# A change to a kernel

A Trainium2 kernel in raw Bass. Each change is traced through the code before it is run; then its result is given, and at the end why.

## The inputs

From the reference program:

~~~python
kernel_name = 'mk_hybrid_d1_jaxref_r8_3d8558'
~~~

The reference program's inputs, by name, type and shape:

~~~text
L0_attn_a_x: float32 [2, 2048, 128]
L0_attn_a_wq: float32 [1, 128, 128]
L0_attn_a_wk: float32 [1, 128, 128]
L0_attn_a_wv: float32 [1, 128, 128]
L0_attn_a_wo: float32 [1, 128, 128]
L0_attn_b_Wq: float32 [128, 1024]
L0_attn_b_Wk: float32 [128, 1024]
L0_attn_b_Wv: float32 [128, 1024]
L0_attn_b_Wf: float32 [128, 1024]
L0_attn_b_Wb: float32 [128, 16]
L0_attn_b_A_log: float32 [16]
L0_attn_b_dt_bias: float32 [1024]
L0_attn_b_Wg: float32 [128, 1024]
L0_attn_b_bg: float32 [1024]
L0_attn_b_Wo: float32 [1024, 128]
L0_attn_b_norm_w: float32 [64]
L0_ffn_W_r: float32 [128, 128]
L0_ffn_W_k: float32 [128, 128]
L0_ffn_W_v: float32 [128, 128]
L0_ffn_mu_r: float32 [128]
L0_ffn_mu_k: float32 [128]
~~~

## The kernel

This version passes the check below. Parts that the changes do not touch are left out, as marked.

~~~python
from contextlib import ExitStack
import numpy as np
import concourse.bass as bass
from concourse import mybir
F32 = mybir.dt.float32
F32R = mybir.dt.float32r
ALU = mybir.AluOpType
ACT = mybir.ActivationFunctionType
AX = mybir.AxisListType
P = 128
B, T, C = 2, 2048, 128
NT = T // P
GT = 4
G = GT * P
NG = T // G
H, D = 16, 64
HD = H * D
NP = H // 2
# ... lines 19 to 24 left out
C_IDENT, C_LAG, C_STRICT, C_NEG, C_TPOS = (k * P for k in range(5))
C_LEFT = 5 * P
C_WIDTH = 5 * P + 1
# ... lines 28 to 42 left out
        self.X, self.tiles, self.xn = X, tiles, xn
# ... lines 44 to 51 left out
    def tile(self, g, j):
        return self.X[:, bass.ds(g.b * NT + g.n * self.tiles + j, 1), :]
# ... lines 54 to 86 left out
    def tile(self, g, j):
        return self.X[:, bass.ds(j * NT + g.m, 1), :]
def qkv_phase(nc, io, X, const, qk_hi, qk_lo, V):
    ctx = ExitStack()
    with ctx:
        sb = lambda name, shape, dt=F32: ctx.enter_context(nc.sbuf_tensor("qkv_" + name, shape, dt))
        sem = lambda name: ctx.enter_context(nc.semaphore("qkv_" + name))
        psum = lambda name: ctx.enter_context(nc.psum_tensor("qkv_" + name, [P, G], F32))
# ... lines 95 to 123 left out
        GROUPS = B * NG
# ... lines 125 to 134 left out
        def exists(g):
            return not isinstance(g.m, int) or 0 <= g.m < GROUPS
# ... lines 137 to 278 left out
        def _(eng):
            eng.wait_ge(loaded_const, 16)
            eng.wait_ge(loaded_w, 16)
            def turn(g):
# ... lines 283 to 313 left out
def attention_phase(nc, io, X, const, qk_hi, qk_lo, V, w5_hi, w5_lo, ffn_weights, tables):
    ctx = ExitStack()
    with ctx:
        sb = lambda name, shape, dt=F32: ctx.enter_context(nc.sbuf_tensor("at_" + name, shape, dt))
        sem = lambda name: ctx.enter_context(nc.semaphore("at_" + name))
# ... lines 319 to 321 left out
        PARTS = 10
        WIDTH = 5 * HD // (B * PARTS)
# ... lines 324 to 334 left out
        s_ps = ctx.enter_context(nc.psum_tensor("at_s_ps", [P, T], F32))
        t_ps = [ctx.enter_context(nc.psum_tensor(f"at_t_ps{k}", [P, G], F32)) for k in range(2)]
        o_ps = [ctx.enter_context(nc.psum_tensor(f"at_o_ps{k}", [P, G], F32)) for k in range(2)]
# ... lines 338 to 347 left out
        o_full, total_step, o_ready = sem("o_full"), sem("total_step"), sem("o_ready")
# ... lines 349 to 376 left out
        def ring(b, job):
# ... lines 378 to 406 left out
        def _(eng):
            def bring_q(b, n):
# ... lines 409 to 414 left out
                at = b * T + n * P
                eng.tensor_copy(q_hi[:, n % 2, :], qk_hi[:, bass.ds(at, P)]).then_inc(q_here, 1)
                eng.tensor_copy(q_lo[:, n % 2, :], qk_lo[:, bass.ds(at, P)]).then_inc(q_here, 1)
            def split_w5(b, k):
                eng.wait_ge(w5_loaded[k % 2], 16 * (b * (PARTS // 2) + k // 2 + 1))
                part = bass.ds((b * PARTS + k) * WIDTH, WIDTH)
# ... lines 421 to 432 left out
        def _(eng):
# ... lines 434 to 436 left out
            def scores(b, n):
                N = b * NT + n
                eng.wait_ge(q_here, 2 * N + 2)
                for j in scored(n):
                    k = bank(n, j)
                    used = max([BLK[m] + i + 1 for k_, m, i in USES if k_ == k and m < n], default=0)
                    eng.wait_ge(exp_ready, b * BLK[NT] + used + CREDIT)
                    width = G if j < n // GT else max(2 * P, (n % GT + 1) * P)
                    at = (B + b) * T + j * G
                    out = s_ps[:, k * G:k * G + width]
                    k_hi, k_lo = qk_hi[:, bass.ds(at, width)], qk_lo[:, bass.ds(at, width)]
                    eng.matmul(out, q_hi[:, n % 2, :], k_hi, start=True, stop=False)
                    eng.matmul(out, q_lo[:, n % 2, :], k_hi, start=False, stop=False)
                    eng.matmul(out, q_hi[:, n % 2, :], k_lo, start=False, stop=True).then_inc(s_full[k], 1)
# ... lines 451 to 454 left out
            def transposes(b, n, j):
                N = b * NT + n
                eng.wait_ge(exp_ready, b * BLK[NT] + BLK[n] + j + 1 + CREDIT)
                bank, full = wait_bank(b, ("probs", n, j))
# ... lines 459 to 478 left out
            def turn_o(b, n):
                eng.wait_ge(o_ready, b * NT + n + 1 + CREDIT)
                bank, full = wait_bank(b, ("oT", n, 0))
                eng.transpose(bank[:, 0:P], o_n[:, n % 2, :], ident).then_inc(full, 1)
            def project_o(b, n):
                k, before = ring(b, ("oT", n, 0))
                eng.wait_ge(t_read[k], before + 1 + CREDIT)
                bank, full = wait_bank(b, ("wo", n, 0))
# ... lines 487 to 509 left out
        def _(eng):
# ... lines 511 to 536 left out
            def residual(b, n):
                k, before = ring(b, ("wo", n, 0))
                eng.wait_ge(t_full[k], before + 1)
                xt = X[:, bass.ds(b * NT + n, 1), :]
                eng.tensor_tensor(xt, t_ps[k][:, 0:P].rearrange("p (t c) -> p t c", t=1), xt, ALU.add).then_inc(t_read[k], 1)
# ... lines 542 to 562 left out
        def _(eng):
            def exponentials(b, n):
# ... lines 565 to 569 left out
                else:
                    eng.wait_ge(o_full, b * NT + CREDIT)
                for j in range(blocks(n)):
                    k, width = bank(n, j), min(G, (n + 1) * P - j * G)
                    eng.activation(probs[:, n % 2, j * G:j * G + width], s_ps[:, k * G:k * G + width], ACT.Exp, bias=ntop[:, n % 2, 1:2],
                                   scale=1.0 / C, accum_out=psums[:, n % 2, j:j + 1]).then_inc(exp_ready, 1)
            def scale_o(b, n):
                N = b * NT + n
                eng.wait_ge(o_full, N + 1 + CREDIT)
                eng.wait_ge(total_step, 2 * N + 2)
                eng.activation(o_n[:, n % 2, :], o_ps[n % 2][:, 0:P], ACT.Copy, scale=total[:, n % 2, 1:2]).then_inc(o_ready, 1)
# ... lines 581 to 592 left out
class FfnWeights:
# ... lines 594 to 608 left out
    def vector(self, eng):
        w, mu, rest, wk, wr = self.w, self.mu, self.rest, self.wk, self.wr
        eng.wait_ge(self.loaded, 32)
        eng.tensor_scalar(rest[:, :], mu[:, :], -1.0, 1.0, ALU.mult, ALU.add).then_inc(self.rest_ready, 1)
        eng.tensor_scalar(wk[:, 0, :], w[:, 1, :], mu[:, 1:2], None, ALU.mult).then_inc(self.scaled, 1)
        eng.wait_ge(self.rest_ready, 1)
        eng.tensor_scalar(wk[:, 1, :], w[:, 1, :], rest[:, 1:2], None, ALU.mult).then_inc(self.scaled, 1)
        eng.tensor_scalar(wr[:, 0, :], w[:, 0, :], mu[:, 0:1], None, ALU.mult).then_inc(self.scaled, 1)
        eng.tensor_scalar(wr[:, 1, :], w[:, 0, :], rest[:, 0:1], None, ALU.mult).then_inc(self.scaled, 1)
        eng.tensor_scalar(self.wv[:, :], w[:, 2, :], 0.5, None, ALU.mult).then_inc(self.scaled, 1)
    def scalar(self, eng):
        eng.wait_ge(self.scaled, 2)
        eng.activation(self.wk_hi[:, :, :], self.wk[:, :, :], ACT.Copy).then_inc(self.wk_hi_ready, 1)
# ... lines 622 to 625 left out
def ffn_phase(nc, X, const, weights, norm, name, out=None, tables=None, next_norm=None):
# ... lines 627 to 629 left out
    with ctx:
        sb = lambda what, shape, dt=F32: ctx.enter_context(nc.sbuf_tensor(name + what, shape, dt))
        sem = lambda what: ctx.enter_context(nc.semaphore(name + what))
        psum = lambda what: ctx.enter_context(nc.psum_tensor(name + what, [P, G], F32))
# ... lines 634 to 645 left out
        o_ps = [psum(f"o_ps{b}") for b in range(2)]
# ... lines 647 to 650 left out
        GROUPS = B * NG
# ... lines 652 to 661 left out
        def exists(g):
            return not isinstance(g.m, int) or 0 <= g.m < GROUPS
# ... lines 664 to 703 left out
        def _(eng):
# ... lines 705 to 709 left out
            def output(g):
                eng.wait_ge(r_ready, g.count(1, AHEAD + 1))
                eng.wait_ge(o_full, g.count(1, AHEAD + 1))
                eng.scalar_tensor_tensor(gated[:, g.b, :], r_tanh[:, g.b, :], 1.0, o_ps[g.b][:, :], ALU.add, ALU.mult).then_inc(gated_ready, 1)
                eng.wait_ge(gated_ready, g.count(1, AHEAD + 1))
                eng.tensor_tensor(tokens(g), gated[:, g.b, :].rearrange("p (t c) -> p t c", t=GT), tokens(g), ALU.add).then_inc(x_ready, 1)
# ... lines 716 to 732 left out
        def _(eng):
# ... lines 734 to 736 left out
            def copy_x(g):
                eng.wait_ge(xt_full, g.count(1, 1))
                if late(g):
                    eng.wait_ge(k_full, g.count(1, -1))
                    eng.wait_ge(r_full, g.count(1, -1))
                    eng.activation(xT[:, g.b, 0:1], xT[:, g.b, G:G + 1], ACT.Copy).then_inc(carried, 1)
                    eng.wait_ge(carried, g.count(1, -1))
                eng.activation(xT[:, g.b, 1:1 + G], xt_ps[g.b][:, :], ACT.Copy).then_inc(xt_ready, 1)
                eng.wait_ge(xt_ready, g.count(1, 1))
                eng.activation(x_hi[:, g.b, :], xT[:, g.b, :], ACT.Copy).then_inc(hi_ready, 1)
            def tanh(g):
                eng.wait_ge(r_full, g.count(1, 1))
                eng.wait_ge(gated_ready, g.count(1, AHEAD - 1))
                eng.activation(r_tanh[:, g.b, :], r_ps[g.b][:, :], ACT.Tanh, scale=0.5).then_inc(r_ready, 1)
            def square(g):
# ... lines 752 to 754 left out
                eng.wait_ge(o_full, g.count(1, AHEAD - 1))
                eng.activation(k_act[:, g.b, :], k_pos[:, g.b, :], ACT.Square).then_inc(k_act_ready, 1)
            def slot(g):
# ... lines 758 to 762 left out
                if tables is not None and isinstance(g.m, int):
                    if g.m < 2:
                        tables.scalar_heads(eng, range(g.m * H // 2, (g.m + 1) * H // 2))
                    elif GROUPS - 2 <= g.m < GROUPS:
                        half = g.m - (GROUPS - 2)
# ... lines 768 to 772 left out
        def _(eng):
            eng.sem_inc(o_full, AHEAD)
            def turn(g):
# ... lines 776 to 790 left out
            def receptance(g):
                eng.wait_ge(xt_ready, g.count(1, 1))
                eng.wait_ge(r_ready, g.count(1, AHEAD - 1))
                for j in range(GT):
                    ps = r_ps[g.b][:, j * P:(j + 1) * P]
# ... lines 796 to 798 left out
            def values(g):
# ... lines 800 to 803 left out
                mm.then_inc(o_full, 1)
            def slot(g):
                if exists(g):
                    turn(g)
                if exists(g.later(-1)):
                    receptance(g.later(-1))
                if exists(g.later(-2)):
                    values(g.later(-2))
                if exists(g.later(-1)):
                    keys(g.later(-1))
            run_slots(eng, slot)
# ... lines 815 to 823 stand in the diff
        return dst, w5[:, k * HALF:(k + 1) * HALF]
    base, odd, part = PROJ.index((kind, 0)) * G, half, k % 2
    src = w5[:, base + part * G:base + (part + 1) * G].rearrange("c (j o d) -> c j o d", j=4, o=2)
    return dst.rearrange("c (j d) -> c j d", j=4), src[:, :, odd, :]
class Ring:
    def __init__(self, jobs, has, steps, banks):
        self.banks = banks
        self.place = {}
        had = [0] * banks
        for m in steps:
            for job in jobs:
                if has(m, job):
                    bank = len(self.place) % banks
                    self.place[m, job] = bank, had[bank]
                    had[bank] += 1
    def turn(self, m, job):
        return self.place[m, job]
class LinearTables:
    def __init__(self, io, const, sb, sem):
# ... lines 843 to 848 stand in the diff
            "cleared", "ones_set"))
    def make_room(self, sb):
        self.w_beta = sb("lt_w_beta", [P, H])
        self.w_out = sb("lt_w_out", [P, NP, P])
# ... lines 853 to 860 stand in the diff
        self.ones = sb("lt_ones", [P, B * H])
        self.zeros = sb("lt_zeros", [P, B, H])
        self.pick = sb("lt_pick", [P, 4, 32])
        self.spread = sb("lt_spread", [P, NP, P], F32R)
        self.parts = sb("lt_parts", [P, B, P], F32R)
        self.state = sb("lt_state", [P, B, NP, D])
    def sync_rates(self, eng):
        src = self.io["a_log"].rearrange("(o n) -> o n", o=1).broadcast_to([P, H])
        eng.dma_start(self.rate[:, :], src).then_inc(self.rates_loaded, 16)
        for half in range(2):
            src = self.io["a_log_pairs"][half:half + 1, :].broadcast_to([D, NP])
            eng.dma_start(self.rate_col[half * D:(half + 1) * D, :], src).then_inc(self.rates_loaded, 16)
    LOADS = 15
    def sync(self, eng):
        io, loaded = self.io, self.loaded
        for half in range(2):
            rows = slice(half * D, (half + 1) * D)
            for odd in range(2):
                chunks = slice(odd * NP // 2, (odd + 1) * NP // 2)
                for row, where in (("dt_bias", self.bias_f), ("bg", self.bias_g)):
                    src = io[row].rearrange("(i h o d) -> d h o i", h=2, o=2, d=D)
                    eng.dma_start(where[rows, chunks], src[:, half, odd, :], allow_slow_non_contiguous=True).then_inc(loaded, 16)
                src = io["w_out"].rearrange("(i h o d) m -> d h o i m", h=2, o=2, d=D)
                eng.dma_start(self.w_out[rows, chunks, :], src[:, half, odd, :, :]).then_inc(loaded, 16)
            src = io["norm_w"].rearrange("(d o) -> d o", o=1)
            eng.dma_start(self.norm_w[rows, :], src).then_inc(loaded, 16)
        eng.dma_start(self.w_beta[:, :], io["wb"]).then_inc(loaded, 16)
    def scalar_rates(self, eng):
# ... lines 889 to 912 stand in the diff
        eng.memset(self.parts[:, :, :].bitcast(F32), 0.0).then_inc(self.cleared, 1)
        eng.memset(self.spread[:, :, :].bitcast(F32), 0.0).then_inc(self.cleared, 1)
        eng.memset(self.zeros[:, :, :], 0.0).then_inc(self.cleared, 1)
        eng.memset(self.mhalf[:, :], -0.5).then_inc(self.cleared, 1)
        eng.memset(self.ones[:, :], 1.0).then_inc(self.cleared, 1)
        eng.memset(self.state[:, :, :, :], 0.0).then_inc(self.cleared, 1)
    def gpsimd_selectors(self, eng):
        eng.wait_ge(self.cleared, 7)
        for r in range(2):
            for low in range(2):
                rows = slice(low * D, (low + 1) * D)
                eng.memset(self.pick[rows, r, 2 * low + r:2 * low + r + 1], 1.0).then_inc(self.ones_set, 1)
                eng.memset(self.pick[rows, 2 + r, 2 * r + low:2 * r + low + 1], 1.0).then_inc(self.ones_set, 1)
        eng.wait_ge(self.ones_set, 8)
        for odd in range(2):
            parts = [self.const[0:32, C_IDENT + at:C_IDENT + at + H].rearrange("p (i r) -> p i r", r=4)[:, :, 2 * odd:2 * odd + 2]
                     .unsqueeze(3).broadcast_to([32, 4, 2, D]) for at in (0, H)]
            where = self.spread[0:32, 4 * odd:4 * odd + 4, :].rearrange("p i (h e) -> p i h e", h=2)
            eng.tensor_tensor(where, parts[0], parts[1], ALU.add).then_inc(self.ones_set, 1)
        eng.wait_ge(self.ones_set, 10)
    def vector(self, eng):
        eng.wait_ge(self.loaded, 16 * self.LOADS)
        eng.tensor_scalar(self.w_out[:, :, :], self.w_out[:, :, :], self.norm_w[:, 0:1], 4.0, ALU.mult, ALU.mult).then_inc(self.w_ready, 1)
        eng.tensor_scalar(self.bias_f[:, :], self.bias_f[:, :], -0.5, None, ALU.mult).then_inc(self.w_ready, 1)
        eng.tensor_scalar(self.bias_g[:, :], self.bias_g[:, :], 0.5, None, ALU.mult).then_inc(self.w_ready, 1)
def linear_phase(nc, X, const, w5_hi, w5_lo, tables, norm, next_norm):
    ctx = ExitStack()
    with ctx:
        sb = lambda what, shape, dt=F32: ctx.enter_context(nc.sbuf_tensor("la_" + what, shape, dt))
        sem = lambda what: ctx.enter_context(nc.semaphore("la_" + what))
        psum = lambda what: ctx.enter_context(nc.psum_tensor("la_" + what, [P, G], F32))
        w_beta, w_out, bias_f, bias_g = tables.w_beta, tables.w_out, tables.bias_f, tables.bias_g
        decay, decay_q, decay_k, decay_s = tables.decay, tables.decay_q, tables.decay_k, tables.decay_s
        mhalf, ones, zeros, pick, spread = tables.mhalf, tables.ones, tables.zeros, tables.pick, tables.spread
        parts, state = tables.parts, tables.state
        ident = const[:, C_IDENT:C_IDENT + P]
        xn = norm.xn
        xT = sb("xT", [P, W])
        x_hi = sb("x_hi", [P, 2, W], F32R)
        x_lo = sb("x_lo", [P, 2, W], F32R)
        k = sb("k", [P, 2, B, HD])
        v = sb("v", [P, 2, B, HD])
        qT = sb("qT", [P, NP, W])
        f = sb("f", [P, NP, W])
# ... lines 957 to 963 stand in the diff
        sq_k = next_norm.xn[:, :, :].rearrange("p b g -> p (b g)")
        ssk = sb("ssk", [P, B * H])
        beta = sb("beta", [P, B * H])
        coef = sb("coef", [P, B * H])
        ssq = sb("ssq", [P, W])
        total = sb("total", [P, W])
# ... lines 970 to 981 stand in the diff
        def has(m, job):
            if job == "xt":
                return exists(m + 2)
            if job in ("su", "sT", "sB", "y", "yt") or job[0] == "b" and job != "be":
# ... lines 986 to 997 stand in the diff
                eng.wait_ge(read[bank], before)
            return bank
        def written(eng, m, job):
            bank, before = ring.turn(m, job)
            eng.wait_ge(full[bank], before + 1)
            return bank
# ... lines 1004 to 1011 stand in the diff
            return ap.unsqueeze(2).broadcast_to([P, H, D])
        def two(bank):
            return ps[bank][:, :].rearrange("p (r t) -> p r t", r=2)
        def four(where):
            return where[:, :].rearrange("p (r t) -> p r t", r=4)
        block = ctx.enter_context(nc.Block())
        @block.tensor
        def _(eng):
            def turn_x(n):
                bank = free(eng, n - 2, "xt")
# ... lines 1022 to 1024 left out
                mm.then_inc(full[bank], 1)
            def betas(n):
# ... lines 1027 to 1030 left out
                mm.then_inc(full[bank], 1)
# ... lines 1032 to 1036 left out
            def by_token(m, job):
                n, b, half = m + 1, int(job[1]) // 2, int(job[1]) % 2
# ... lines 1039 to 1041 left out
                at = (AT_K if job[0] == "k" else AT_V) + half * G
                three(ps[bank][:, :], (x_hi[:, n % 2, tile(b)], x_lo[:, n % 2, tile(b)]),
                      (w5_hi[:, at:at + G], w5_lo[:, at:at + G])).then_inc(full[bank], 1)
            def by_feature(m, job):
                n = m + 1 if job[0] == "q" else m
                bank = free(eng, m, job)
                for r in range(2):
                    at = {"q": AT_Q, "f": AT_F, "g": AT_G}[job[0]] + (2 * int(job[1]) + r) * P
                    mm = three(ps[bank][:, r * W:(r + 1) * W], (w5_hi[:, at:at + P], w5_lo[:, at:at + P]),
                               (x_hi[:, n % 2, :], x_lo[:, n % 2, :]))
                mm.then_inc(full[bank], 1)
            def turn_k(m, j):
                taken(eng, m, f"k{j}")
                b, half = j // 2, j % 2
                bank = free(eng, m, f"kT{j}")
                for r in range(4):
# ... lines 1058 to 1104 stand in the diff
                    if m == 0:
                        eng.wait_ge(tables.ones_set, 10)
                    eng.wait_ge(s["qsq_ready"], 2 * (m + 1))
                else:
                    eng.wait_ge(s["usq_ready"], B * m)
                for r in range(2):
                    for quad in range(4):
                        chunk = 2 * quad + r if job == "sq" else 4 * r + quad
                        mm = eng.matmul(ps[bank][32 * quad:32 * (quad + 1), 0:W], pick[:, r if job == "sq" else 2 + r, :],
                                        sq[:, chunk, :], start=(r == 0), stop=(r == 1))
                mm.then_inc(full[bank], 1)
            def turn_totals(m):
# ... lines 1117 to 1120 left out
                mm.then_inc(full[bank], 1)
            def turn_scales(m):
                eng.wait_ge(s["scale_step"], 3 * m)
# ... lines 1124 to 1126 left out
                mm.then_inc(full[bank], 1)
            def spread_scales(m, j):
# ... lines 1129 to 1133 left out
                mm.then_inc(full[bank], 1)
            def project_out(m):
# ... lines 1136 to 1140 left out
                mm.then_inc(full[bank], 1)
            def turn_y(m):
                taken(eng, m, "y")
                bank = free(eng, m, "yt")
                for b in range(B):
                    mm = eng.transpose(ps[bank][:, tile(b)], yT[:, tile(b)], ident)
                mm.then_inc(full[bank], 1)
            def step(m):
                prv, now, nxt = exists(m - 1), exists(m), exists(m + 1)
                if now:
                    by_feature(m, "f0")
# ... lines 1152 to 1158 stand in the diff
                    by_feature(m, "f1")
                if nxt:
                    by_token(m, "k0")
# ... lines 1162 to 1168 stand in the diff
                if now:
                    by_feature(m, "f3")
                if nxt:
                    turn_k(m, 0)
                    by_token(m, "v0")
                    turn_k(m, 1)
                if now:
                    sum_squares(m, "sq")
                    by_feature(m, "g0")
                if nxt:
                    by_token(m, "k2")
# ... lines 1180 to 1183 left out
                if prv:
                    turn_scales(m)
                if now:
                    by_feature(m, "g2")
                if prv:
                    spread_scales(m, 0)
                    spread_scales(m, 1)
                if now:
                    by_feature(m, "g3")
                if prv:
                    spread_scales(m, 2)
                    spread_scales(m, 3)
                if nxt:
                    by_token(m, "v1")
# ... lines 1198 to 1240 stand in the diff
                    eng.tensor_tensor(sq[:, part, :], qT[:, part, :], qT[:, part, :], ALU.mult).then_inc(s["qsq_ready"], 1)
            def guard_q(m):
                bank = written(eng, m, "sq")
                eng.tensor_scalar(ssq[:, :], ps[bank][:, 0:W], L2_EPS ** 2, 256 * RMS_EPS, ALU.max, ALU.mult).then_inc(read[bank], 1)
            def add_totals(m):
                taken(eng, m - 1, "sq")
                bank = written(eng, m, "su")
                eng.tensor_tensor(total[:, :], ps[bank][:, 0:W], ssq[:, :], ALU.add).then_inc(read[bank], 1)
            def gather_totals(m):
                bank = written(eng, m, "sT")
                rows = ps[bank][:, 0:W].rearrange("p (q r) -> p q r", r=32)
                eng.tensor_copy(scale[:, :, :].rearrange("p b (j r) -> p (b j) r", r=4), rows[:, :, 0:4]).then_inc(read[bank], 1)
            def scale_u(m, j):
                eng.wait_ge(s["ug_ready"], B * m)
                bank = written(eng, m, f"b{j}")
                part = u[:, 2 * j:2 * j + 2, :]
                eng.tensor_tensor(part, two(bank), part, ALU.mult).then_inc(read[bank], 1)
            def sum_k(n, b):
# ... lines 1259 to 1261 left out
                eng.tensor_reduce(ssk[:, b * H:(b + 1) * H], by_head(sq_k), AX.X, ALU.add).then_inc(s["ksq_summed"], 1)
            def guard_k(n):
                eng.wait_ge(s["ksq_summed"], B * (n + 1))
                eng.tensor_scalar(ssk[:, :], ssk[:, :], L2_EPS ** 2, 4.0, ALU.max, ALU.mult).then_inc(s["ssk_ready"], 1)
            def gate_o(m, b):
                eng.wait_ge(s["o_full"], B * m + b + 1)
                taken(eng, m, "f3")
                if b == 0 and m > 0:
                    written(eng, m, "y")
                for odd in range(2):
                    part = slice(odd * NP // 2, (odd + 1) * NP // 2)
                    eng.scalar_tensor_tensor(u[:, part, tile(b)], f[:, part, tile(b)], 1.0, four(o_ps[odd]),
                                             ALU.add, ALU.mult).then_inc(s["u_ready"], 1)
            def gate_u(m, b):
                taken(eng, m, "g3")
# ... lines 1277 to 1287 stand in the diff
                ys = ps[bank][:, 0:W].rearrange("p (b t c) -> p b t c", b=B, t=1)
                eng.tensor_tensor(xs, ys, xs, ALU.add).then_inc(read[bank], 1)
            def normalize(n):
                written(eng, n - 4, "xt")
                norm.normalize(eng, Tile(0, n))
# ... lines 1293 to 1305 stand in the diff
                if now:
                    guard_q(m)
                if nxt:
                    sum_k(m + 1, 0)
                if prv:
                    for j in range(4):
                        scale_u(m, j)
                if nxt:
# ... lines 1314 to 1336 stand in the diff
        def _(eng):
# ... lines 1338 to 1344 stand in the diff
            def silu_q(m, j):
                if j == 0 and exists(m):
                    eng.wait_ge(s["qd_ready"], B * (m + 1))
                    eng.wait_ge(s["qsq_ready"], 2 * (m + 1))
                bank = written(eng, m, f"q{j}")
                eng.activation(qT[:, 2 * j:2 * j + 2, :], two(bank), ACT.Silu).then_inc(read[bank], 1)
            def gates(m, kind, j):
                where, bias = (f, bias_f) if kind == "f" else (gate, bias_g)
                if j == 0 and m > 0:
                    if kind == "f":
                        eng.wait_ge(s["u_ready"], 2 * B * m)
                    else:
                        eng.wait_ge(s["ug_ready"], B * m)
# ... lines 1358 to 1361 left out
                act.then_inc(read[bank], 1)
            def copy_kT(m, j):
                b, half = j // 2, j % 2
                bank = written(eng, m, f"kT{j}")
                eng.activation(kT[:, b, 4 * half:4 * half + 4, :], four(ps[bank]), ACT.Copy).then_inc(read[bank], 1)
            def copy_scales(m):
                bank = written(eng, m, "sB")
                eng.activation(scT[:, :], ps[bank][:, 0:W], ACT.Copy).then_inc(read[bank], 1)
            def copy_y(m):
                bank = written(eng, m, "y")
                eng.activation(yT[:, :], ps[bank][:, 0:W], ACT.Copy).then_inc(read[bank], 1)
            def copy_x(n):
# ... lines 1374 to 1377 left out
                eng.activation(xT[:, :], ps[bank][:, 0:W], ACT.Copy).then_inc(s["xt_ready"], 1)
                eng.activation(x_hi[:, n % 2, :], ps[bank][:, 0:W], ACT.Copy).then_inc(read[bank], 1)
            def beta_tanh(n):
# ... lines 1381 to 1383 left out
                eng.activation(beta[:, :], ps[bank][:, 0:B * H], ACT.Tanh, scale=0.5).then_inc(read[bank], 1)
# ... lines 1385 to 1389 left out
            def square_u(m, b):
                eng.wait_ge(s["u_ready"], 2 * (B * m + b + 1))
                if b == 0:
                    written(eng, m, "sq")
                eng.activation(sq[:, :, tile(b)], u[:, :, tile(b)], ACT.Square).then_inc(s["usq_ready"], 1)
            def step(m):
                prv, now, nxt = exists(m - 1), exists(m), exists(m + 1)
# ... lines 1397 to 1452 left out
        def _(eng):
# ... lines 1454 to 1459 left out
            def coefficients(n):
                taken(eng, n - 1, "be")
                eng.tensor_tensor(beta[:, :], beta[:, :], ones[:, :], ALU.add).then_inc(s["coef_step"], 1)
                eng.wait_ge(s["ssk_ready"], n + 1)
                if n > 0:
                    eng.wait_ge(s["vb_ready"], B * n)
                eng.tensor_tensor(coef[:, :], ssk[:, :], mhalf[:, :], ALU.pow).then_inc(s["coef_step"], 1)
                eng.wait_ge(s["coef_step"], 3 * n + 2)
                eng.tensor_tensor(coef[:, :], coef[:, :], beta[:, :], ALU.mult).then_inc(s["coef_step"], 1)
            def weigh_v(n, b):
                eng.wait_ge(s["coef_step"], 3 * (n + 1))
                taken(eng, n - 1, f"v{2 * b}")
                taken(eng, n - 1, f"v{2 * b + 1}")
                own = by_head(v[:, n % 2, b, :])
                eng.tensor_tensor(own, own, over_d(coef[:, b * H:(b + 1) * H]), ALU.mult).then_inc(s["vb_ready"], 1)
            def decay_keys(n, b):
                eng.wait_ge(s["ksq_ready"], B * n + b + 1)
                for half in range(2):
                    written(eng, n - 1, f"kT{2 * b + half}")
                own = by_head(k[:, n % 2, b, :])
                eng.tensor_tensor(own, own, over_d(decay_k[:, :]), ALU.mult).then_inc(s["kd_ready"], 1)
            def decay_queries(m, b):
# ... lines 1482 to 1493 stand in the diff
                eng.tensor_tensor(scale[:, :, :], scale[:, :, :], powers, ALU.pow).then_inc(s["scale_step"], 1)
                eng.wait_ge(s["scale_step"], 3 * m - 2)
                high = parts[:, :, 0:H]
                eng.tensor_tensor(high, scale[:, :, :], zeros[:, :, :], ALU.add).then_inc(s["scale_step"], 1)
                eng.wait_ge(s["scale_step"], 3 * m - 1)
                eng.tensor_tensor(parts[:, :, H:2 * H], scale[:, :, :], high.bitcast(F32), ALU.subtract).then_inc(s["scale_step"], 1)
            def step(m):
# ... lines 1501 to 1523 stand in the diff
                    next_norm.first_gpsimd(eng)
            step(STEPS[0])
            tables.gpsimd_clear(eng)
            tables.gpsimd_selectors(eng)
            for m in STEPS[1:]:
                step(m)
def build(nc, io, out):
    ctx = ExitStack()
    with ctx:
        sb = lambda name, shape, dt=F32: ctx.enter_context(nc.sbuf_tensor(name, shape, dt))
        X = sb("X", [P, B * NT, C])
        const = sb("const", [P, C_WIDTH])
        w5_hi = sb("w5_hi", [P, 5 * HD], F32R)
        w5_lo = sb("w5_lo", [P, 5 * HD], F32R)
        sem = lambda name: ctx.enter_context(nc.semaphore(name))
        weights = FfnWeights(io, sb, sem)
        tables = LinearTables(io, const, sb, sem)
# ... lines 1541 to 1553 left out
def constants():
    s = np.arange(P)[:, None]
    t = np.arange(P)[None, :]
    const = np.zeros((P, C_WIDTH), np.float32)
# ... lines 1558 to 1563 left out
    half = C // 2
# ... lines 1565 to 1568 left out
def kernel(**inputs):
# ... lines 1570 to 1572 left out
    const, cos, sin = constants()
# ... lines 1574 to 1602 left out
~~~

## The check

Each version is built for the chip and then run in the instruction-level simulator with its race detector on. The run must end, and the outputs must be finite and agree with the reference within bounds. A version can fail by a data race, a semaphore race, a deadlock, NaN or inf, wrong values, a read of memory that it has not written, or a refusal by the build. The simulator fills memory that was never written with NaN and refuses most reads of bytes that still belong to an earlier tile.

## Change 1, to the kernel above

~~~diff
--- before.py
+++ after.py
@@ -815,9 +815,12 @@
 PROJ = [("k", 0), ("k", 1), ("v", 0), ("v", 1), ("q", 0), ("q", 1), ("f", 0), ("f", 1), ("g", 0), ("g", 1)]
 W = B * P
 HALF = G // 2
+L = P // 2
 AT_K, AT_V, AT_Q, AT_F, AT_G = (k * HD for k in range(5))
 def place_of(h):
     return (h % 2) * (NP // 2) + h // 4, slice((h // 2) % 2 * D, ((h // 2) % 2 + 1) * D)
+def chunk(c):
+    return slice(c * L, (c + 1) * L)
 def w5_part(dst, w5, k):
     kind, half = PROJ[k // 2]
     if kind not in "fg":
@@ -843,6 +846,8 @@
         self.io, self.const = io, const
         self.rate = sb("lt_rate", [P, H])
         self.rate_col = sb("lt_rate_col", [P, NP])
+        self.lag = sb("lt_lag", [P, L])
+        self.strict = sb("lt_strict", [P, L])
         self.rates_loaded, self.loaded, self.rate_step, self.rate_ready, self.decay_exp, self.decay_ready, self.w_ready, self.cleared, self.ones_set = (
             sem("lt_" + n) for n in (
             "rates_loaded", "loaded", "rate_step", "rate_ready", "decay_exp", "decay_ready", "w_ready",
@@ -853,8 +858,8 @@
         self.norm_w = sb("lt_norm_w", [P, 1])
         self.bias_f = sb("lt_bias_f", [P, NP])
         self.bias_g = sb("lt_bias_g", [P, NP])
-        self.decay = sb("lt_decay", [P, H, P])
-        self.decay_q = sb("lt_decay_q", [P, NP, P])
+        self.decay = sb("lt_decay", [P, H, L])
+        self.decay_q = sb("lt_decay_q", [P, NP, L])
         self.decay_k = sb("lt_decay_k", [P, H])
         self.decay_s = sb("lt_decay_s", [P, NP])
         self.mhalf = sb("lt_mhalf", [P, B * H])
@@ -889,24 +894,29 @@
         eng.wait_ge(self.rates_loaded, 16 * 3)
         for r in (self.rate, self.rate_col):
             eng.activation(r[:, :], r[:, :], ACT.Exp).then_inc(self.rate_step, 1)
+        for c in range(2):
+            for where, at in ((self.lag, C_LAG), (self.strict, C_STRICT)):
+                eng.activation(where[chunk(c), :], self.const[chunk(c), at + c * L:at + (c + 1) * L], ACT.Copy).then_inc(self.rate_step, 1)
     def gpsimd_rates(self, eng):
-        eng.wait_ge(self.rate_step, 2)
+        eng.wait_ge(self.rate_step, 6)
         for r in (self.rate, self.rate_col):
             eng.tensor_scalar(r[:, :], r[:, :], 1e30, -1.0, ALU.min, ALU.mult).then_inc(self.rate_ready, 1)
     def scalar_heads(self, eng, heads):
         for h in heads:
-            eng.activation(self.decay[:, h, :], self.const[:, C_LAG:C_LAG + P], ACT.Exp,
+            eng.activation(self.decay[:, h, :], self.lag[:, :], ACT.Exp,
                            scale=self.rate[:, h:h + 1]).then_inc(self.decay_exp, 1)
     def scalar_pairs(self, eng, pairs):
         for r in pairs:
-            eng.activation(self.decay_q[:, r, :], self.const[:, C_TPOS:C_TPOS + P], ACT.Exp,
+            eng.activation(self.decay_q[:, r, :], self.const[:, C_TPOS:C_TPOS + L], ACT.Exp,
                            scale=self.rate_col[:, r:r + 1]).then_inc(self.decay_exp, 1)
     def scalar_rest(self, eng):
-        eng.activation(self.decay_k[:, :], self.rate[:, :], ACT.Exp, scale=self.const[:, C_LEFT:C_LEFT + 1]).then_inc(self.decay_exp, 1)
-        eng.activation(self.decay_s[:, :], self.rate_col[:, :], ACT.Exp, scale=float(P)).then_inc(self.decay_exp, 1)
+        for c, left in enumerate((C_LAG + L, C_LEFT)):
+            eng.activation(self.decay_k[chunk(c), :], self.rate[chunk(c), :], ACT.Exp,
+                           scale=self.const[chunk(c), left:left + 1]).then_inc(self.decay_exp, 1)
+        eng.activation(self.decay_s[:, :], self.rate_col[:, :], ACT.Exp, scale=float(L)).then_inc(self.decay_exp, 1)
     def gpsimd_strict(self, eng):
         eng.wait_ge(self.decay_exp, H)
-        strict = self.const[:, C_STRICT:C_STRICT + P].unsqueeze(1).broadcast_to([P, H, P])
+        strict = self.strict[:, :].unsqueeze(1).broadcast_to([P, H, L])
         eng.tensor_tensor(self.decay[:, :, :], self.decay[:, :, :], strict, ALU.mult).then_inc(self.decay_ready, 1)
     def gpsimd_clear(self, eng):
         eng.memset(self.pick[:, :, :], 0.0).then_inc(self.cleared, 1)
@@ -957,7 +967,7 @@
         gate = sb("gate", [P, NP, W])
         kT = sb("kT", [P, B, NP, P])
         qdT = sb("qdT", [P, B, NP, P])
-        pT = sb("pT", [P, H, P])
+        pT = sb("pT", [P, H, L])
         faded = sb("faded", [P, B, NP, D])
         u = sb("u", [P, NP, W])
         sq = sb("sq", [P, NP, W])
@@ -970,12 +980,13 @@
         scale = sb("scale", [P, B, H])
         scT = sb("scT", [P, W], F32R)
         yT = sb("yT", [P, W])
-        BANKS = 6
+        BANKS = 5
         ps = [psum(f"ps{r}") for r in range(BANKS)]
         o_ps = [psum(f"o_ps{r}") for r in range(2)]
+        s_ps = psum("s_ps")
         full, read = bank_sems(sem, "full", BANKS), bank_sems(sem, "read", BANKS)
         names = ("xt_ready xlo_ready beta_ready qsq_ready ksq_ready usq_ready ksq_summed ssk_ready coef_step vb_ready kd_ready "
-                 "qd_ready faded o_full u_ready ug_ready scale_step").split()
+                 "qd_ready faded_first faded_second o_full u_ready ug_ready scale_step up_full up_read").split()
         s = {n: sem(n) for n in names}
         def exists(m):
             return 0 <= m < NT
@@ -986,12 +997,10 @@
                 return exists(m - 1)
             if job == "be" or job[0] in "kqv":
                 return exists(m + 1) if job != "sq" else exists(m)
-            if job in ("up0", "up1"):
-                return exists(m) and exists(m + 1)
             return exists(m)
         STEPS = range(-2, NT + 1)
-        ring = Ring(("f0 be s00 s01 su f1 k0 sT s10 s11 f2 k1 f3 kT0 v0 kT1 sq g0 k2 g1 k3 sB g2 b0 b1 g3 b2 b3 v1 v2 y up0 s20 s21 "
-                     "v3 yt xt s30 s31 q0 q1 kT2 q2 kT3 q3 up1").split(), has, STEPS, BANKS)
+        ring = Ring(("f0 be s00 s01 su f1 k0 sT f2 k1 f3 kT0 v0 kT1 sq g0 k2 g1 k3 sB g2 b0 b1 g3 b2 b3 v1 v2 y s10 s11 "
+                     "v3 yt xt q0 q1 kT2 q2 kT3 q3").split(), has, STEPS, BANKS)
         def free(eng, m, job):
             bank, before = ring.turn(m, job)
             if before:
@@ -1004,8 +1013,12 @@
         def taken(eng, m, job):
             bank, before = ring.turn(m, job)
             eng.wait_ge(read[bank], before + 1)
+        def updated(m, b, c):
+            return 4 * m + (2 * b + c if m < NT - 1 else b) + 1
         def tile(b):
             return slice(b * P, (b + 1) * P)
+        def part(b, c):
+            return slice(b * P + c * L, b * P + (c + 1) * L)
         def by_head(ap):
             return ap.rearrange("p (h d) -> p h d", d=D)
         def over_d(ap):
@@ -1058,47 +1071,54 @@
                     pair = 4 * half + r
                     mm = eng.transpose(ps[bank][:, r * P:(r + 1) * P], k[:, (m + 1) % 2, b, pair * P:(pair + 1) * P], ident)
                 mm.then_inc(full[bank], 1)
-            def scores(m, b, half):
-                if b == 0 and half == 0:
+            def scores(m, b):
+                if b == 0:
                     for job in ("kT2", "kT3", "q3"):
                         taken(eng, m - 1, job)
-                banks = [free(eng, m, f"s{2 * b + half}{odd}") for odd in range(2)]
-                for r in range(4):
-                    for odd, bank in enumerate(banks):
-                        rows, pair = slice(odd * D, (odd + 1) * D), 4 * half + r
-                        mm = eng.matmul(ps[bank][:, r * P:(r + 1) * P], kT[rows, b, pair, :], qT[rows, pair, tile(b)], start=True, stop=True)
-                        if r == 3:
-                            mm.then_inc(full[bank], 1)
+                banks = [free(eng, m, f"s{b}{odd}") for odd in range(2)]
+                for r in range(NP):
+                    for c in range(2):
+                        for odd, bank in enumerate(banks):
+                            rows = slice(odd * D, (odd + 1) * D)
+                            mm = eng.matmul(ps[bank][chunk(c), r * L:(r + 1) * L], kT[rows, b, r, chunk(c)], qT[rows, r, part(b, c)],
+                                            start=True, stop=True)
+                            if r == NP - 1 and c == 1:
+                                mm.then_inc(full[bank], 1)
             def attend(m, b):
                 eng.wait_ge(s["vb_ready"], B * m + b + 1)
-                eng.wait_ge(s["qd_ready"], B * m + b + 1)
-                if m > 0:
-                    taken(eng, m - 1, f"up{b}")
                 if m > 0 or b > 0:
                     eng.wait_ge(s["u_ready"], 2 * (B * m + b))
-                for half in range(2):
-                    for odd in range(2):
-                        taken(eng, m, f"s{2 * b + half}{odd}")
-                    for r in range(2):
-                        i = 2 * half + r
-                        for h in (4 * i, 4 * i + 2, 4 * i + 1, 4 * i + 3):
+                for odd in range(2):
+                    taken(eng, m, f"s{b}{odd}")
+                for i in range(4):
+                    for c in range(2):
+                        for h, own in ((4 * i, c), (4 * i + 2, c), (4 * i + 1, 1 - c), (4 * i + 3, 1 - c)):
                             rows = place_of(h)[1]
-                            eng.matmul(o_ps[h % 2][rows, tile(i)], v[:, m % 2, b, h * D:(h + 1) * D], pT[:, h, :],
-                                       start=(i == 0), stop=False, skip_group_check=True)
+                            eng.matmul(o_ps[h % 2][rows, part(i, own)], v[chunk(own), m % 2, b, h * D:(h + 1) * D], pT[chunk(own), h, :],
+                                       start=(i == 0 and c == 0), stop=False, skip_group_check=True)
+            def recall(m, b, c):
+                if c == 0:
+                    eng.wait_ge(s["qd_ready"], B * m + b + 1)
+                    if m > 0:
+                        eng.wait_ge(s["up_read"], updated(m - 1, b, 1))
+                else:
+                    eng.wait_ge(s["up_read"], updated(m, b, 0))
                 for i in range(4):
                     for h in (4 * i, 4 * i + 3, 4 * i + 2, 4 * i + 1):
                         rows, own = place_of(h)[1], slice(h % 2 * D, (h % 2 + 1) * D)
-                        mm = eng.matmul(o_ps[h % 2][rows, tile(i)], state[own, b, h // 2, :], qdT[own, b, h // 2, :],
+                        mm = eng.matmul(o_ps[h % 2][rows, part(i, c)], state[own, b, h // 2, :], qdT[own, b, h // 2, chunk(c)],
                                         start=False, stop=True, skip_group_check=True)
-                mm.then_inc(s["o_full"], 1)
-            def update(m, b):
-                bank = free(eng, m, f"up{b}")
+                if c == 1:
+                    mm.then_inc(s["o_full"], 1)
+            def update(m, b, c):
                 eng.wait_ge(s["kd_ready"], B * m + b + 1)
+                if updated(m, b, c) > 1:
+                    eng.wait_ge(s["up_read"], updated(m, b, c) - 1)
                 for h in range(H):
                     rows, cols = slice((h % 2) * D, (h % 2 + 1) * D), slice(h * D, (h + 1) * D)
-                    mm = eng.matmul(ps[bank][rows, (h // 2) * D:(h // 2 + 1) * D], k[:, m % 2, b, cols], v[:, m % 2, b, cols],
+                    mm = eng.matmul(s_ps[rows, (h // 2) * D:(h // 2 + 1) * D], k[chunk(c), m % 2, b, cols], v[chunk(c), m % 2, b, cols],
                                     start=True, stop=True)
-                mm.then_inc(full[bank], 1)
+                mm.then_inc(s["up_full"], 1)
             def sum_squares(m, job):
                 bank = free(eng, m, job)
                 if job == "sq":
@@ -1152,7 +1172,7 @@
                 if nxt:
                     betas(m + 1)
                 if now:
-                    scores(m, 0, 0)
+                    scores(m, 0)
                 if prv:
                     sum_squares(m, "su")
                 if now:
@@ -1162,7 +1182,6 @@
                 if prv:
                     turn_totals(m)
                 if now:
-                    scores(m, 0, 1)
                     by_feature(m, "f2")
                 if nxt:
                     by_token(m, "k1")
@@ -1198,43 +1217,49 @@
                     by_token(m, "v2")
                 if now:
                     attend(m, 0)
+                    recall(m, 0, 0)
+                    update(m, 0, 0)
                 if prv:
                     project_out(m)
+                if now:
+                    recall(m, 0, 1)
                 if now and nxt:
-                    update(m, 0)
-                if now:
-                    scores(m, 1, 0)
+                    update(m, 0, 1)
+                if now:
+                    scores(m, 1)
                 if nxt:
                     by_token(m, "v3")
                 if prv:
                     turn_y(m)
                 if exists(m + 2):
                     turn_x(m + 2)
-                if now:
-                    scores(m, 1, 1)
                 if nxt:
                     by_feature(m, "q0")
                     by_feature(m, "q1")
                     turn_k(m, 2)
                     by_feature(m, "q2")
+                if now:
+                    attend(m, 1)
+                    recall(m, 1, 0)
+                    update(m, 1, 0)
+                if nxt:
                     turn_k(m, 3)
-                if now:
-                    attend(m, 1)
-                if nxt:
                     by_feature(m, "q3")
+                if now:
+                    recall(m, 1, 1)
                 if now and nxt:
-                    update(m, 1)
+                    update(m, 1, 1)
             for m in STEPS:
                 step(m)
         @block.vector
         def _(eng):
-            def decayed(m, b, half):
-                if half == 0 and (m > 0 or b > 0):
+            def decayed(m, b):
+                if m > 0 or b > 0:
                     eng.wait_ge(s["o_full"], B * m + b)
                 for odd in range(2):
-                    bank = written(eng, m, f"s{2 * b + half}{odd}")
-                    heads = slice(8 * half + odd, 8 * half + 8, 2)
-                    eng.tensor_tensor(pT[:, heads, :], four(ps[bank]), decay[:, heads, :], ALU.mult).then_inc(read[bank], 1)
+                    bank = written(eng, m, f"s{b}{odd}")
+                    eng.tensor_tensor(pT[:, odd::2, :], ps[bank][:, :].rearrange("p (r t) -> p r t", r=NP), decay[:, odd::2, :],
+                                      ALU.mult).then_inc(read[bank], 1)
             def square_q(m):
                 taken(eng, m - 1, "q3")
                 for part in (slice(0, 4), slice(4, 8)):
@@ -1277,11 +1302,11 @@
                 eng.wait_ge(s["usq_ready"], B * m + b + 1)
                 eng.scalar_tensor_tensor(u[:, :, tile(b)], gate[:, :, tile(b)], 1.0, u[:, :, tile(b)],
                                          ALU.add, ALU.mult).then_inc(s["ug_ready"], 1)
-            def new_state(m, b):
-                bank = written(eng, m, f"up{b}")
-                eng.wait_ge(s["faded"], B * m + b + 1)
-                eng.tensor_tensor(state[:, b, :, :], ps[bank][:, :].rearrange("p (r e) -> p r e", r=NP), faded[:, b, :, :],
-                                  ALU.add).then_inc(read[bank], 1)
+            def new_state(m, b, c):
+                eng.wait_ge(s["up_full"], updated(m, b, c))
+                eng.wait_ge(s["faded_second" if c else "faded_first"], B * m + b + 1)
+                eng.tensor_tensor(state[:, b, :, :], s_ps[:, :].rearrange("p (r e) -> p r e", r=NP), faded[:, b, :, :],
+                                  ALU.add).then_inc(s["up_read"], 1)
             def residual(m):
                 bank = written(eng, m, "yt")
                 xs = X[:, :, :].rearrange("p (b t) c -> p b t c", b=B)[:, :, m - 1:m, :]
@@ -1293,13 +1318,14 @@
             def step(m):
                 prv, now, nxt = exists(m - 1), exists(m), exists(m + 1)
                 if now:
-                    decayed(m, 0, 0)
+                    decayed(m, 0)
+                if prv and now:
+                    new_state(m - 1, 1, 1)
                 if prv:
                     add_totals(m)
                     gate_u(m - 1, 1)
                     gather_totals(m)
                 if now:
-                    decayed(m, 0, 1)
                     square_q(m)
                 if now and exists(m + 2):
                     normalize(m + 2)
@@ -1314,23 +1340,22 @@
                     sum_k(m + 1, 1)
                     guard_k(m + 1)
                 if now:
+                    new_state(m, 0, 0)
                     gate_o(m, 0)
-                    decayed(m, 1, 0)
-                if now and nxt:
-                    new_state(m, 0)
+                    decayed(m, 1)
                 if m == NT:
                     next_norm.first_vector(eng)
                 if prv:
                     residual(m)
-                if now:
-                    decayed(m, 1, 1)
+                if now and nxt:
+                    new_state(m, 0, 1)
+                if now:
                     gate_u(m, 0)
                 if m >= -1 and exists(m + 3):
                     norm.moments(eng, Tile(0, m + 3))
                 if now:
+                    new_state(m, 1, 0)
                     gate_o(m, 1)
-                if now and nxt:
-                    new_state(m, 1)
             for m in STEPS:
                 step(m)
         @block.scalar
@@ -1338,7 +1363,7 @@
             def silu_token(m, job):
                 n, b, half = m + 1, int(job[1]) // 2, int(job[1]) % 2
                 if exists(m - 1):
-                    written(eng, m - 1, f"up{b}")
+                    eng.wait_ge(s["up_full"], updated(m - 1, b, 1))
                 bank = written(eng, m, job)
                 where = k if job[0] == "k" else v
                 eng.activation(where[:, n % 2, b, half * G:(half + 1) * G], ps[bank][:, :], ACT.Silu).then_inc(read[bank], 1)
@@ -1482,12 +1507,14 @@
                 taken(eng, m - 1, "q3")
                 if m > 0:
                     eng.wait_ge(s["o_full"], B * (m - 1) + b + 1)
-                eng.tensor_tensor(qdT[:, b, :, :], qT[:, :, tile(b)], decay_q[:, :, :], ALU.mult).then_inc(s["qd_ready"], 1)
-            def fade(m, b):
-                if m > 0:
-                    taken(eng, m - 1, f"up{b}")
+                by_chunk = lambda ap: ap.rearrange("p r (c t) -> p r c t", c=2)
+                eng.tensor_tensor(by_chunk(qdT[:, b, :, :]), by_chunk(qT[:, :, tile(b)]),
+                                  decay_q[:, :, :].unsqueeze(2).broadcast_to([P, NP, 2, L]), ALU.mult).then_inc(s["qd_ready"], 1)
+            def fade(m, b, c):
+                if m > 0 or c > 0:
+                    eng.wait_ge(s["up_read"], updated(m, b, 0) if c else updated(m - 1, b, 1))
                 over_e = decay_s[:, :].unsqueeze(2).broadcast_to([P, NP, D])
-                eng.tensor_tensor(faded[:, b, :, :], state[:, b, :, :], over_e, ALU.mult).then_inc(s["faded"], 1)
+                eng.tensor_tensor(faded[:, b, :, :], state[:, b, :, :], over_e, ALU.mult).then_inc(s["faded_second" if c else "faded_first"], 1)
             def invert_totals(m):
                 taken(eng, m, "sT")
                 powers = mhalf[:, :].rearrange("p (b h) -> p b h", b=B)
@@ -1501,23 +1528,26 @@
                 prv, now, nxt = exists(m - 1), exists(m), exists(m + 1)
                 if now:
                     decay_queries(m, 0)
-                if now and nxt:
-                    fade(m, 0)
+                if now:
+                    fade(m, 0, 0)
                 if prv:
                     invert_totals(m)
                 if now:
                     decay_queries(m, 1)
-                if now and nxt:
-                    fade(m, 1)
+                    fade(m, 1, 0)
                 if nxt:
                     decay_keys(m + 1, 0)
                     coefficients(m + 1)
                     weigh_v(m + 1, 0)
+                if now and nxt:
+                    fade(m, 0, 1)
                 if exists(m + 2):
                     low_x(m + 2)
                 if nxt:
                     weigh_v(m + 1, 1)
                     decay_keys(m + 1, 1)
+                if now and nxt:
+                    fade(m, 1, 1)
                 if m >= -1 and exists(m + 3):
                     norm.inverse_roots(eng, Tile(0, m + 3))
                 if m == NT:
~~~

### Trace

1. Hunks in order.
- `L = 64`, `chunk(c)`: new slices.
- `lag`, `strict` [P, L]: new SBUF tiles. `decay` and `decay_q` narrow to L.
- `scalar_rates`: four copies on `rate_step`; the `gpsimd_rates` wait goes from 2 to 6. `decay_k` is written per chunk (`decay_exp` +1); `decay_s` scale becomes L.
- `pT` [P, H, L]; `BANKS` 6 to 5, plus `s_ps`; semaphores `faded_first`, `faded_second`, `up_full`, `up_read`; ring jobs `up*`, `s2*`, `s3*` removed.
- `updated`, `part`: new counters and slices.
- Tensor: `scores` per chunk, `attend` split into `attend` and `recall`, `update` into `s_ps`, new step order.
- Vector: `decayed`, `new_state`, new order. Scalar: the `silu_token` wait. GpSimd: `decay_queries`, `fade`, new order.

2. Space. PSUM holds 5 + 2 + 1 = 8 banks, the same as 6 + 2. SBUF gains 512 bytes per partition and loses 4096 (`decay`), 2048 (`decay_q`) and 4096 (`pT`).

3. Tables. `lag` and `strict` are written by scalar copies over both partition halves, counted 3 to 6 on `rate_step`. GpSimd waits for 6 before `gpsimd_strict` can run. What orders `scalar_heads` after the instructions that raise `rate_ready`, and the order against the `const` load, are left out. `gpsimd_strict` waits `decay_exp >= H`; whether the 16 heads come first is decided in left-out lines. `C_LAG + L` gives 64 − s or 63 − s on rows 0 to 63, and `C_LEFT` gives the matching value on rows 64 to 127, provided both use one offset; `constants()` is left out.

4. `updated`. Tensor order is (m,0,0), (m,0,1), (m,1,0), (m,1,1), giving 1 to 4 at m=0 and 29 to 32 at m=7. At m=15 only c=0 runs: 61 and 62. Vector order in step m is `new_state(m - 1, 1, 1)`, (m,0,0), (m,0,1), (m,1,0), so `up_read` counts the same sequence. `update` waits `up_read >= updated - 1`, so `s_ps` is drained before each rewrite. `silu_token` asks at most `updated(13, 1, 1)` = 56.

5. Deadlock through `faded_*`? `new_state(m, b, 0)` needs `faded_first >= 2m+b+1` and `fade(m, b, 0)` runs for all 16 tiles; `faded_second` runs for m ≤ 14 in order b=0, 1. `fade(m, 1, 0)` waits for `new_state(m - 1, 1, 1)`, second in the vector step, which needs `update(m-1, 1, 1)` and `fade(m-1, 1, 1)`, both from the previous step. `fade(m, 0, 1)` waits for `new_state(m, 0, 0)`, which needs `update(m, 0, 0)`; the tensor jobs before it need `qd_ready` and `scale_step`, issued earlier on GpSimd. These waits form no cycle.

6. Deadlock through the five-bank ring? In a middle step the tail is y, s10, s11, v3, yt, xt, q0, q1, kT2, q2, kT3, q3, each waiting for the job five places back. `xt` waits for the read of s10 (`decayed(m, 1)`, which needs `o_full` from `recall(m, 0, 1)`, already issued). `q2` waits for `residual(m)`, which precedes `new_state(m, 0, 1)` and needs only `turn_y`. `k0` now waits for the read of `be`, `f2` for `add_totals`, whose vector predecessor `new_state(m - 1, 1, 1)` is free of step m. The scalar step order is left out, so scalar reads cannot be walked.

7. `state`, `faded`, `pT`, `qdT`. `new_state(m, b, 0)` overwrites `state` after `up_full`, raised by a matmul issued after `recall(m, b, 0)`; the Trainium skill, TensorE: Matmul & The Clock Gate, states that matmuls start and end in program order. `fade(m, b, 1)` rewrites `faded` after `up_read >= updated(m, b, 0)`. `decayed` and `decay_queries` wait on `o_full`, now raised by `recall(m, b, 1)`, later than every reader of `pT` and `qdT`.

8. PSUM bits in `o_ps`. For i=0, c=0 the list is (0, own 0), (2, own 0), (1, own 1), (3, own 1): rows 0:64 and 64:128 of each bank get one `start=True`. The remaining writes hit columns `part(i, own)` whose bits were cleared, and overwrite. All 8 column blocks per row half are written, then `recall` adds once. The sums are consistent.

9. Row tiles. The Trainium skill, PSUM — Partial Sum Buffer, warns that TensorE writes from different row tiles of one tiling mode into one bank and quadrant collide unless software synchronises them. The row tile follows the operands' start partition. `scores` keeps odd=0 (rows 0:64) and odd=1 (rows 64:128) in separate banks. `update(m, b, c)` uses one row tile, and a semaphore wait separates it from the next.

10. Does `attend` keep row tiles apart? Written as (bank, output rows, row tile), c=0 gives (0, 0:64, t0), (0, 64:128, t0), (1, 0:64, t1), (1, 64:128, t1). Then c=1 gives (0, 0:64, t1), (0, 64:128, t1), (1, 0:64, t0), (1, 64:128, t0). So bank 1 rows 0:64 is written from t1 and, four matmuls later, from t0. No semaphore lies between. The old `attend` contracted `v` and `pT` over all 128 partitions and had no such pair.

11. Is the pair ordered through the array? Bank 0: (rows 0:64, t0) is followed by (bank 1, rows 0:64, t1), then (bank 0, rows 0:64, t1). No matmul on array tile (t0, column 0) lies between the first and the third, and the third follows directly after (bank 1, 64:128, t1). The distance in step 10 holds here too: four matmuls, with two on the other bank as spacing.

12. The same pattern in `recall`. Order 4i, 4i+3, 4i+2, 4i+1 uses row tile h % 2 into bank h % 2, so `recall` alone never mixes row tiles in a bank. The last `attend` group (i=3, c=1) writes bank 0 from t1 and bank 1 from t0; `recall(m, b, 0)` then writes bank 0 rows 0:64 from t0 and bank 1 rows 64:128 from t1. The second comes two matmuls after (bank 1, 64:128, t0). The waits on `qd_ready` and `up_read` between them carry nothing about the `attend` matmuls' completion. All are 64×64 tiles with 64 fp32 columns, beyond the four columns at which the error was measured.

13. Weighing. Counts, waits, space and accumulation close on printed lines. The open item is steps 10 to 12: matmuls of different row tiles write one bank and quadrant of `o_ps` with only queue order between them, on every schedule, from `attend(0, 0)` onward. Program-order completion does not close it, because tiles on different row groups overlap in time, starting a few nanoseconds apart. The spacing of two to four matmuls is no synchronisation. The forecast is a PSUM bank conflict in `o_ps`, met at the first `attend`, ahead of any value comparison; a pass would need the detector to accept that spacing.

Verdict before the run: it fails with a data race (chance of passing: 42 in 100).

### Result

The version failed with a data race.

~~~text
PsumBankConflict: PSUM bank conflict (core 0): PE WRITE(la_o_ps0) and the earlier PE WRITE(la_o_ps0) both use PSUM bank 5, partitions 0-31, and nothing orders them: the earlier instruction is PE instruction #1374 and engine PE is only synchronized with PE instructions through #1352. PSUM collision: two Tensor Engine matmuls from different row tiles (stationary operands at SBUF partitions 0 and 64, tiling mode 64x64) write the same PSUM bank quadrant (partitions 0-63 and 0-63) without ordering. The PE array runs different row tiles of one tiling mode concurrently; on trn2 this is NRT error 1004 (PSUM_COLLISION) at 4 or more fp32 columns per matmul and silently wrong sums at 1-2 columns.
Prior Instruction I-4712 :  PE Matmult wait:S[la_read2]>=5 out=[dt.float32@la_o_ps0_set:[[512, 64], [1, 64]]] in=[dt.float32@la_pT_set:[[1024, 64], [1, 64]], dt.float32@la_v_set:[[4096, 64], [1, 64]]] start_tensor_calc=True stop_tensor_calc=False tile_size=(64, 64) tile_position=(0, 0) 
Current Instruction I-4716 :  PE Matmult out=[dt.float32@la_o_ps0_set+64:[[512, 64], [1, 64]]] in=[dt.float32@la_pT_set+65536:[[1024, 64], [1, 64]], dt.float32@la_v_set+262144:[[4096, 64], [1, 64]]] start_tensor_calc=False stop_tensor_calc=False tile_size=(64, 64) tile_position=(64, 0) 
~~~

## Trying a fix

Steps 10 and 11 found this. I-4712 is the `h=0`, `c=0` matmul of `attend(0, 0)` and I-4716 the `h=0`, `c=1` one: tile positions (0, 0) and (64, 0), both in `la_o_ps0`, unordered. With the matmuls in this order, a repair needs a completion wait or an explicit drain wherever a bank's row tile changes within one tiling mode, including before `recall`.

~~~diff
--- before.py
+++ after.py
@@ -987,5 +987,5 @@
         full, read = bank_sems(sem, "full", BANKS), bank_sems(sem, "read", BANKS)
         names = ("xt_ready xlo_ready beta_ready qsq_ready ksq_ready usq_ready ksq_summed ssk_ready coef_step vb_ready kd_ready "
-                 "qd_ready faded_first faded_second o_full u_ready ug_ready scale_step up_full up_read").split()
+                 "qd_ready faded_first faded_second o_full u_ready ug_ready scale_step up_full up_read attended").split()
         s = {n: sem(n) for n in names}
         def exists(m):
@@ -1091,10 +1091,13 @@
                 for odd in range(2):
                     taken(eng, m, f"s{b}{odd}")
-                for i in range(4):
-                    for c in range(2):
-                        for h, own in ((4 * i, c), (4 * i + 2, c), (4 * i + 1, 1 - c), (4 * i + 3, 1 - c)):
+                for c in range(2):
+                    for i in range(4):
+                        for h, own in ((4 * i, 1 - c), (4 * i + 2, 1 - c), (4 * i + 1, c), (4 * i + 3, c)):
                             rows = place_of(h)[1]
-                            eng.matmul(o_ps[h % 2][rows, part(i, own)], v[chunk(own), m % 2, b, h * D:(h + 1) * D], pT[chunk(own), h, :],
-                                       start=(i == 0 and c == 0), stop=False, skip_group_check=True)
+                            mm = eng.matmul(o_ps[h % 2][rows, part(i, own)], v[chunk(own), m % 2, b, h * D:(h + 1) * D], pT[chunk(own), h, :],
+                                            start=(i == 0 and c == 0), stop=False, skip_group_check=True)
+                    if c == 0:
+                        mm.then_inc(s["attended"], 1)
+                        eng.wait_ge(s["attended"], B * m + b + 1)
             def recall(m, b, c):
                 if c == 0:
~~~

The first pass writes bank 0 from row tile 64 and bank 1 from row tile 0. After the wait, the second pass uses 0 and 64, exactly the tiles of `recall`, and the next `attend` follows `u_ready`. Each bank and row half still gets its `start=True` first. One more semaphore is needed; the count `B * m + b + 1` is met by the matmul just issued. The remaining risk is a fault behind this one, in left-out scalar order or `constants()`. Chance of passing: 84 in 100.

The patched version passed the check.

The run confirms that the check accepts the `attended` wait and the new order of `attend`; the patched version was not run on a chip. The patch cures the fault. The text before the patch asks for a wait "including before `recall`"; none was added there, because the second pass already uses the row tiles of `recall` and the row tile no longer changes. What it gives up is the overlap between the two passes.

## Why change 1 failed

The rule comes from the Trainium skill, PSUM — Partial Sum Buffer: matmuls from different row tiles of one tiling mode may not write one bank and quadrant without software synchronisation. Before the change, `v[:, m % 2, b, ...]` contracted over all 128 partitions as one row tile. At 64 fp32 columns the skill and the message both give error 1004 on a chip.

The trace in hindsight. Steps 10 and 11 decided it; step 11 names the reported bank 0 pair.

Step 6 is false twice. "`xt` waits for the read of s10": five places back is `y`; `q0` waits for s10. "`f2` for `add_totals`": `f2` waits for s01, read by `decayed(m, 0)`; `k1` waits for `su`.

Step 12's second conflict, `attend` into `recall`, was not reached in the failing run. The patched version lacks it, because its second pass writes each bank from the row tile that `recall` uses.

Steps 3 and 6 rested on left-out lines, so step 13's "Counts, waits, space and accumulation close on printed lines" claimed too much for the waits. The failing run settles that the build accepts the kernel and that a spacing of four matmuls is no ordering. The patched version's pass bears out the waits and counts that the failing run never reached.

To carry over. When a change splits a 128-partition contraction into chunks of 64 or 32 partitions, list bank, output partitions and operand start partition for each matmul in issue order. Wherever one bank and quadrant changes row tile within a tiling mode, check for an explicit drain, or for a wait that can pass only once the earlier matmul, or one issued after it, has completed. It may wait on that matmul's own semaphore, as with `attended`, or reach it through another engine, as `u_ready` does through `o_full`.
